# A change to a kernel

A Trainium2 kernel in raw Bass. Each change is traced through the code before it is run; then its result is given, and at the end why.

## The inputs

From the reference program:

~~~python
kernel_name = 'mk_vit_tower_postln_d1_tok_img768_r4_ba472e'
~~~

The reference program's inputs, by name, type and shape:

~~~text
x: float32 [16, 3, 112, 112]
L0_tok_W: float32 [192, 768]
L0_tok_b: float32 [192]
L0_attn_Wq: float32 [192, 192]
L0_attn_Wk: float32 [192, 192]
L0_attn_Wv: float32 [192, 192]
L0_attn_Wu: float32 [192, 192]
L0_attn_Wg: float32 [36, 192]
L0_attn_Wo: float32 [192, 192]
L0_attn_prior_mu: float32 [1, 1, 12, 16]
L0_attn_prior_log_tau: float32 [1, 1, 12, 1]
L0_ffn_gate_weight: float32 [16, 192]
L0_ffn_Wg: float32 [16, 768, 192]
L0_ffn_Wu: float32 [16, 768, 192]
L0_ffn_Wd: float32 [16, 192, 768]
L0_ffn_Ws_g: float32 [384, 192]
L0_ffn_Ws_u: float32 [384, 192]
L0_ffn_Ws_d: float32 [192, 384]
~~~

## The kernel

This version passes the check below. Parts that the changes do not touch are left out, as marked.

~~~python
from contextlib import ExitStack
import concourse.bass as bass
from concourse import mybir
ALU = mybir.AluOpType
ACT = mybir.ActivationFunctionType
AX_X = mybir.AxisListType.X
F32 = mybir.dt.float32
I32 = mybir.dt.int32
U32 = mybir.dt.uint32
F32R = mybir.dt.float32r
IMAGES, PATCH, SIDE = 16, 16, 7
L = SIDE * SIDE
TOKENS = IMAGES * L
PIX = 3 * PATCH * PATCH
D = 192
H, DH = 12, 16
TT = 2 * L
NT = TOKENS // TT
KX = PIX // 128
DK = D // 2
E = 16
CAP = -(-TOKENS * 2 // E)
F = 4 * D
FK = F // 128
FS = F // 2
FSK = FS // 128
HALF = TOKENS // 2
ROUNDS = -(-CAP // 8)
YT = 112
NY = TOKENS // YT
CH = 256
NCH = F // CH
G6 = 6
EPS = 1e-5
RING = 4
SMALL = 4
C_ID, C_TRI, C_REV = 0, 128, 128 + TT
C_COS = C_REV + CAP
C_SIN = C_COS + DH
C_HM = C_SIN + DH
C_T = C_HM + G6
C_RT = C_T + 1
C_ONE = C_RT + 1
C_N = C_ONE + 128
P_B, P_MU, P_TAU, P_N = 0, D, 2 * D, 2 * D + H
QK, VU = 2 * D, 2 * D + 2 * H
def build(nc, x, w_patch, w_proj, w_o, params, consts, w_gate, w_gu, w_d, ws_gu, ws_d, out):
    h1_dram = nc.dram_tensor("h1_rows", (TOKENS, D), F32, kind="Internal").ap()
    y_dram = nc.dram_tensor("y_rows", (TOKENS, D), F32, kind="Internal").ap()
    with ExitStack() as ctx:
        def sb(name, shape, dt=F32):
            return ctx.enter_context(nc.sbuf_tensor(name, shape, dt))
        def sem(name):
            return ctx.enter_context(nc.semaphore(name))
        bank = [ctx.enter_context(nc.psum_tensor(f"bank{i}", [128, 512], F32)) for i in range(8)]
        cst = sb("cst", [128, C_N])
        wgate_sb = sb("wgate_sb", [DK, 2, 2 * E])
        h1 = sb("h1", [TT, NT, D])
        h1T = sb("h1T", [DK, 2, TOKENS])
        wgu_sb = sb("wgu_sb", [DK, 2, 2, 2 * F])
        wd_sb = sb("wd_sb", [128, RING, FK, D])
        wsgu_sb = sb("wsgu_sb", [DK, 2, 2 * FS])
        wsd_sb = sb("wsd_sb", [128, FSK, D])
        silu_s = sb("silu_s", [128, 2, HALF])
        hsT = sb("hsT", [128, FSK, TOKENS])
        attention = ctx.enter_context(ExitStack())
        def sa(name, shape, dt=F32):
            return attention.enter_context(nc.sbuf_tensor(name, shape, dt))
        par = sa("par", [TT, P_N])
        wo_sb = sa("wo_sb", [DK, 2, D])
        h0 = sa("h0", [TT, NT, D])
        qk = sa("qk", [TT, NT, QK])
# ... lines 73 to 87 left out
        def sproj(name, shape, dt=F32):
            return projections.enter_context(nc.sbuf_tensor(name, shape, dt))
# ... lines 90 to 104 left out
        pT = sa("pT", [TT, 2, H * TT])
        mix = sa("mix", [TT, 2, H * 3 * DH])
        o_sum = sa("o_sum", [TT, 2, D])
        o_att = sa("o_att", [TT, SMALL, D])
        o_sq = sa("o_sq", [TT, 2, D])
        o_var = sa("o_var", [TT, SMALL, 3 * H])
        o_n = sa("o_n", [TT, SMALL, D])
        oT = sa("oT", [DK, 2, 2 * TT])
        r1 = sa("r1", [TT, SMALL, D])
        bn1 = sa("bn1", [TT, SMALL, 6])
        mv1 = sa("mv1", [TT, SMALL, 4])
        attention.close()
        w_hi = sb("w_hi", [DK, 2, 2, 2 * F], F32R)
        w_lo = sb("w_lo", [DK, 2, 2, 2 * F], F32R)
        rank_in = sb("rank_in", [64, HALF])
        top_val = sb("top_val", [48, 8 * ROUNDS])
        top_idx = sb("top_idx", [48, 8 * ROUNDS], U32)
        top_row = sb("top_row", [48, CAP])
        top_T = sb("top_T", [CAP, 2, 48])
        pick = sb("pick", [CAP, 5, E])
        row_i = sb("row_i", [CAP, E], I32)
        score = sb("score", [CAP, E])
        xg = sb("xg", [CAP, RING, D])
        x_hi = sb("x_hi", [DK, 2, 2 * CAP], F32R)
        x_lo = sb("x_lo", [DK, 2, 2 * CAP], F32R)
        silu_g = sb("silu_g", [CAP, NCH, CH])
        hid = sb("hid", [CAP, 2, F])
        hidT = sb("hidT", [128, FK, CAP])
        o_exp = sb("o_exp", [CAP, 2, D])
        y_base = sb("y_base", [TT, 2, NT, D])
        y = sb("y", [YT, NY, D])
        bn2 = sb("bn2", [YT, NY, 6])
        mv2 = sb("mv2", [YT, NY, 2])
        std2 = sb("std2", [YT, 3, NY])
        y_n = sb("y_n", [YT, NY, D])
        consts_in, wp_in, proj_in, rest_in = (sem(n) for n in ("consts_in", "wp_in", "proj_in", "rest_in"))
        x_in = [sem(f"x_in{j}") for j in range(NT)]
        h1_out = sem("h1_out")
        embed_done, h0_ready, h0T_psum, h0T_ready = (sem(n) for n in (
            "embed_done", "h0_ready", "h0T_psum", "h0T_ready"))
# ... lines 145 to 159 left out
        ws_in = sem("ws_in")
        wgu_in = [sem(f"wgu_in{n}") for n in range(2)]
        wd_in = [sem(f"wd_in{n}") for n in range(RING)]
        xg_in = [sem(f"xg_in{n}") for n in range(RING)]
        logit_psum, logit_ready, shared_gu, silu_s_ready, hs_ready, top_ready, top_psum, topT_ready, rev_psum = (
            sem(n) for n in ("logit_psum", "logit_ready", "shared_gu", "silu_s_ready", "hs_ready", "top_ready",
                             "top_psum", "topT_ready", "rev_psum"))
        pick_ready, row_ready, score_ready, shared_y, base_ready, base_added, base_out, y_add, y_in = (
            sem(n) for n in ("pick_ready", "row_ready", "score_ready", "shared_y", "base_ready", "base_added",
                             "base_out", "y_add", "y_in"))
        x_psum, x_hi_ready, x_lo_ready, w_hi_ready, w_lo_ready, w_lo0_ready = (sem(n) for n in (
            "x_psum", "x_hi_ready", "x_lo_ready", "w_hi_ready", "w_lo_ready", "w_lo0_ready"))
        gu_done, silu_ready, h_ready, turn_a, turn_b, turned_a, turned_b, down_done, out_ready = (
# ... lines 173 to 175 left out
        v_order, p_order = sem("v_order"), sem("p_order")
        ident = cst[:, C_ID:C_ID + 128]
        tri = cst[0:TT, C_TRI:C_TRI + TT]
        rev = cst[0:CAP, C_REV:C_REV + CAP]
        ones_row = cst[0:1, C_ONE:C_ONE + TT]
        def heads(ap, n=H):
            return ap.rearrange("p (h e) -> p h e", h=n)
        def spread_q(eng, j, g):
            eng.wait_ge(qkT_ready, j + 1)
            if j >= 2:
                eng.wait_ge(score_done, 4 * (j - 1))
            return eng.tensor_tensor(q_exp[:, j % 2, g, :].rearrange("p (h t) -> p h t", h=G6),
                                     qkT[:, j % 2, g * TT:(g + 1) * TT].rearrange("p (o t) -> p o t", o=1)
                                     .broadcast_to([DK, G6, TT]),
                                     cst[0:DK, C_HM:C_HM + G6].rearrange("p (h o) -> p h o", o=1)
                                     .broadcast_to([DK, G6, TT]), ALU.mult)
        def over_experts(eng, step):
            for e in range(RING - 1):
                step(e, e)
            with eng.Fori(0, E // RING - 1) as i:
                for k in range(RING - 1, 2 * RING - 1):
                    step(i * RING + k, k % RING)
            for e in range(E - 1, E + 1):
                step(e, e % RING)
        def known(e, least=None, most=None):
            return not isinstance(e, int) or ((least is None or e >= least) and (most is None or e <= most))
        block = ctx.enter_context(nc.Block())
        @block.sync
        def _(sp):
            sp.dma_start(wp_sb[:, :], w_patch).then_inc(wp_in, 16)
            for j in range(NT):
                sp.dma_start(x_sb[:, j, :], x[j]).then_inc(x_in[j], 16)
                if j == 0:
                    sp.dma_start(wproj_sb[:, :, :], w_proj).then_inc(proj_in, 16)
            sp.dma_start(wo_sb[:, :, :], w_o).then_inc(wo_in, 16)
            sp.dma_start(wgate_sb[:, :, :], w_gate).then_inc(rest_in, 16)
            sp.dma_start(wsgu_sb[:, :, :], ws_gu).then_inc(ws_in, 16)
            sp.dma_start(wsd_sb[:, :, :], ws_d).then_inc(ws_in, 16)
            for e in range(2):
                sp.dma_start(wgu_sb[:, e, :, :], w_gu[e]).then_inc(wgu_in[e], 16)
            for e in range(RING):
                sp.dma_start(wd_sb[:, e, :, :], w_d[e]).then_inc(wd_in[e], 16)
            for j in range(NT):
                sp.wait_ge(h1_ready, j + 1)
                sp.dma_start(h1_dram[j * TT:(j + 1) * TT, :], h1[:, j, :]).then_inc(h1_out, 16)
            sp.wait_ge(base_added, 1)
            sp.dma_start(y_dram.rearrange("(j p) d -> p j d", j=NT), y_base[:, 1, :, :]).then_inc(base_out, 16)
            def load_gu(e, k):
                sp.wait_ge(w_lo_ready, (e - 2) * NCH if known(e, 3) else 0)
                sp.dma_start(wgu_sb[:, k % 2, :, :], w_gu[e]).then_inc(wgu_in[k % 2], 16)
            def load_d(e, k):
                sp.wait_ge(down_done, e - RING + 1)
                sp.dma_start(wd_sb[:, k, :, :], w_d[e]).then_inc(wd_in[k], 16)
            sp.wait_ge(w_lo0_ready, 1)
            sp.dma_start(wgu_sb[:, 0, :, :], w_gu[2]).then_inc(wgu_in[0], 16)
            load_gu(3, 3)
            with sp.Fori(0, E // RING - 1) as i:
                for k in range(RING):
                    load_gu(i * RING + RING + k, k)
                    load_d(i * RING + RING + k, k)
            sp.wait_ge(y_add, 16 * E)
            sp.dma_start(y[:, :, :], y_dram.rearrange("(p t) d -> p t d", t=NY)).then_inc(y_in, 16)
            out_rows = out.rearrange("(p t) d -> p t d", t=NY)
            for part in (slice(0, 4), slice(4, NY)):
                sp.wait_ge(y_norm, part.stop)
                sp.dma_start(out_rows[:, part, :], y_n[:, part, :]).then_inc(y_out, 16)
            sp.wait_ge(y_out, 32)
        @block.tensor
        def _(pe):
            def embed(j):
                pe.wait_ge(x_in[j], 16)
                if j >= 2:
                    pe.wait_ge(h0_ready, j - 1)
                for c in range(KX):
                    last = pe.matmul(bank[j % 2][0:TT, 0:D], x_sb[:, j, c * TT:(c + 1) * TT],
                                     wp_sb[:, c * D:(c + 1) * D], start=(c == 0), stop=(c == KX - 1))
                last.then_inc(embed_done, 1)
            def turn_h0(j):
                pe.wait_ge(h0_ready, j + 1)
                if j >= 1:
                    pe.wait_ge(h0T_ready, j)
                for c in range(2):
                    last = pe.transpose(bank[2][0:DK, c * TT:(c + 1) * TT], h0[:, j, c * DK:(c + 1) * DK],
                                        ident[0:TT, 0:TT])
                last.then_inc(h0T_psum, 1)
            def project(j):
# ... lines 262 to 265 left out
                for b, c0, n, done in ((3, 0, QK, qk_psum), (4, QK, VU, vug_psum)):
                    b += 3 * (j % 2)
                    parts = [(x, w, c) for c in range(2)
                             for x, w in ((h0T_hi, wproj_hi), (h0T_hi, wproj_lo), (h0T_lo, wproj_hi))]
                    for m, (x, w, c) in enumerate(parts):
                        last = pe.matmul(bank[b][0:TT, 0:n], x[:, j % 2, c * TT:(c + 1) * TT], w[:, c, c0:c0 + n],
                                         start=(m == 0), stop=(m == len(parts) - 1))
                    last.then_inc(done, 1)
            def sum_u(j):
                pe.wait_ge(vug_ready, j + 1)
                if j >= 1:
                    pe.wait_ge(s_ready, j)
                pe.matmul(bank[5][0:TT, 0:D], tri, vug[:, j, D:2 * D], start=True, stop=False)
                pe.matmul(bank[5][0:TT, 0:D], ones_row, mu_row[:, :], start=False, stop=True).then_inc(usum_done, 1)
# ... lines 280 to 295 left out
            def turn_qk(j):
                if j < 1:
                    pe.wait_ge(qk_read, NT)
                pe.wait_ge(qk_ready, j + 1)
                if j >= 1:
                    pe.wait_ge(qkT_ready, j)
                for c in range(4):
                    last = pe.transpose(bank[3][0:DK, c * TT:(c + 1) * TT], qk[:, j, c * DK:(c + 1) * DK],
                                        ident[0:TT, 0:TT])
                last.then_inc(qkT_psum, 1)
            def scores(j):
                pe.wait_ge(qkT_ready, j + 1)
                if j == 0:
                    pe.wait_ge(h0_ready, NT)
                for g in range(4):
                    pe.wait_ge(q_exp_ready if g < 2 else q_exp_pool, j + 1)
                    n = 4 * j + g
                    if n >= 2:
                        pe.wait_ge(p_ready, n - 1)
                    pe.matmul(bank[n % 2][0:TT, 0:3 * TT], qkT[:, j % 2, (2 + g // 2) * TT:(3 + g // 2) * TT],
                              q_exp[:, j % 2, g // 2, (g % 2) * 3 * TT:(g % 2 + 1) * 3 * TT],
                              start=True, stop=True).then_inc(score_done, 1)
# ... lines 318 to 331 left out
            def turn_o(j):
                pe.wait_ge(on_ready, j + 1)
                if j >= 1:
                    pe.wait_ge(oT_ready, j)
                for c in range(2):
                    last = pe.transpose(bank[6][0:DK, c * TT:(c + 1) * TT], o_n[:, j % SMALL, c * DK:(c + 1) * DK],
                                        ident[0:TT, 0:TT])
                last.then_inc(oT_psum, 1)
            def project_o(j):
                pe.wait_ge(oT_ready, j + 1)
                if j >= 1:
                    pe.wait_ge(r1_ready, j)
                for c in range(2):
                    last = pe.matmul(bank[7][0:TT, 0:D], oT[:, j % 2, c * TT:(c + 1) * TT], wo_sb[:, c, :],
                                     start=(c == 0), stop=(c == 1))
                last.then_inc(wo_done, 1)
            def turn_h1(j):
                pe.wait_ge(h1_ready, j + 1)
                if j >= 1:
                    pe.wait_ge(h1T_ready, j)
                for c in range(2):
                    last = pe.transpose(bank[2][0:DK, c * TT:(c + 1) * TT], h1[:, j, c * DK:(c + 1) * DK],
                                        ident[0:TT, 0:TT])
                last.then_inc(h1T_psum, 1)
            def shared(m):
                n, f = divmod(m, FSK)
                if m >= 2:
                    pe.wait_ge(hs_ready, m - 1)
                for b, f0 in ((0, f * 128), (3, FS + f * 128)):
                    for c in range(2):
                        last = pe.matmul(bank[b + m % 2][:, 0:HALF], wsgu_sb[:, c, f0:f0 + 128],
                                         h1T[:, c, n * HALF:(n + 1) * HALF], start=(c == 0), stop=(c == 1))
                last.then_inc(shared_gu, 1)
            turn_qk(0)
            pe.wait_ge(s_all, 1)
            pe.transpose(bank[5][0:NT * H, 0:TT], es_s[:, 1, :], ident[0:TT, 0:TT]).then_inc(sT_psum, 1)
            scores(0)
            turn_qk(1)
            pe.wait_ge(sT_exp, 1)
            pe.transpose(bank[7][0:TT, 0:NT * H], sT[:, 2, :], ident[0:NT * H, 0:NT * H]).then_inc(es_psum, 1)
            scores(1)
            turn_qk(2)
# ... lines 374 to 407 left out
                    last = pe.matmul(bank[6 + j % 2][0:TT, 0:D], hsT[:, f, j * TT:(j + 1) * TT], wsd_sb[:, f, :],
                                     start=(f == 0), stop=(f == FSK - 1))
                last.then_inc(shared_y, 1)
            pe.wait_ge(top_ready, 1)
            pe.transpose(bank[5][0:CAP, 0:48], top_val[:, 0:CAP], ident[0:48, 0:48])
            pe.transpose(bank[5][0:CAP, 48:96], top_row[:, :], ident[0:48, 0:48]).then_inc(top_psum, 1)
            pe.wait_ge(topT_ready, 1)
            pe.matmul(bank[2][0:CAP, 0:2 * E], rev, top_T[:, :, 32:48], start=True, stop=True).then_inc(rev_psum, 1)
            def turn_x(e, k):
                pe.wait_ge(xg_in[k], (e - k) * (16 // RING) + 16)
                if known(e, 1):
                    pe.wait_ge(x_lo_ready, e)
                for c in range(2):
                    last = pe.transpose(bank[6][0:DK, c * CAP:(c + 1) * CAP], xg[:, k, c * DK:(c + 1) * DK],
                                        ident[0:CAP, 0:CAP])
                last.then_inc(x_psum, 1)
            def gate_up(e, k, c):
                if known(e, 1):
                    pe.wait_ge(h_ready, e * NCH - NCH + c + 1)
                    pe.wait_ge(w_lo_ready, e * NCH - NCH + c + 1)
                parts = [(x, w, n) for n in range(2) for x, w in ((x_hi, w_hi), (x_hi, w_lo), (x_lo, w_hi))]
                for m, (x, w, n) in enumerate(parts):
                    last = pe.matmul(bank[c][0:CAP, 0:2 * CH], x[:, k % 2, n * CAP:(n + 1) * CAP],
                                     w[:, k % 2, n, c * 2 * CH:(c + 1) * 2 * CH],
                                     start=(m == 0), stop=(m == len(parts) - 1))
                last.then_inc(gu_done, 1)
            def turn_hidden(e, k, tiles, b, done):
                for n, c in enumerate(tiles):
                    last = pe.transpose(bank[b][:, n * CAP:(n + 1) * CAP], hid[:, k % 2, c * 128:(c + 1) * 128],
                                        ident[0:CAP, 0:CAP])
                last.then_inc(done, 1)
            def step(e, k):
                last_k = (k - 1) % RING
                if known(e, None, E - 1):
                    pe.wait_ge(x_lo_ready, e + 1)
                    gate_up(e, k, 0)
                if known(e, None, E - 2):
                    turn_x(e + 1, (k + 1) % RING)
                if known(e, 1):
                    pe.wait_ge(h_ready, e * NCH)
                    turn_hidden(e - 1, last_k, range(4, FK), 4, turn_b)
                if known(e, None, E - 1):
                    gate_up(e, k, 1)
                if known(e, 1):
                    pe.wait_ge(wd_in[last_k], (e - 1 - last_k) * (16 // RING) + 16)
                    pe.wait_ge(turned_a, e)
                    pe.wait_ge(turned_b, e)
                    if known(e, 2):
                        pe.wait_ge(out_ready, e - 1)
                    for c in range(FK):
                        last = pe.matmul(bank[5][0:CAP, 0:D], hidT[:, c, :], wd_sb[:, last_k, c, :],
                                         start=(c == 0), stop=(c == FK - 1))
                    last.then_inc(down_done, 1)
                if known(e, None, E - 1):
                    gate_up(e, k, 2)
                    pe.wait_ge(h_ready, e * NCH + 2)
                    turn_hidden(e, k, range(4), 3, turn_a)
            pe.wait_ge(base_ready, NT)
            turn_x(0, 0)
            pe.wait_ge(w_lo0_ready, 1)
            pe.wait_ge(row_ready, 1)
            over_experts(pe, step)
        @block.scalar
        def _(act):
            act.dma_start(cst[:, :], consts).then_inc(consts_in, 16)
            act.dma_start(par[:, :], params).then_inc(consts_in, 16)
            def copy_qkT(j):
                act.wait_ge(qkT_psum, j + 1)
                if j >= 2:
                    act.wait_ge(score_done, 4 * (j - 1))
                act.copy(qkT[:, j % 2, :], bank[3][0:DK, 0:4 * TT]).then_inc(qkT_ready, 1)
            act.wait_ge(tau_clip, 1)
            act.activation(tau[:, 1, :], tau[:, 0, :], ACT.Exp).then_inc(tau_exp, 1)
            def upper_h0T(j):
                act.wait_ge(h0T_psum, j + 1)
                if j >= 2:
                    act.wait_ge(vug_psum, j - 1)
                act.copy(h0T_hi[:, j % 2, :], bank[2][0:DK, 0:2 * TT]).then_inc(h0T_hi_ready, 1)
            def projected(j):
                act.wait_ge(vug_psum, j + 1)
                act.copy(vug[:, j, :], bank[4 + 3 * (j % 2)][0:TT, 0:VU]).then_inc(vug_ready, 1)
                act.wait_ge(qk_ready, j + 1)
                if j >= 2:
                    act.wait_ge(n2_ready, j - 1)
                act.activation(squares[:, j % 2, :], qk[:, j, :], ACT.Square).then_inc(sq_ready, 1)
            act.wait_ge(wv_ready, 2)
            act.copy(wproj_hi[:, :, :], wproj_sb[:, :, :]).then_inc(wproj_hi_ready, 1)
            for j in range(NT):
                upper_h0T(j)
# ... lines 497 to 510 left out
            def square_o(j):
                act.wait_ge(att_ready, j + 1)
                if j >= 2:
                    act.wait_ge(ovar_ready, j - 1)
                act.activation(o_sq[:, j % 2, :], o_att[:, j % SMALL, :], ACT.Square).then_inc(osq_ready, 1)
            def root_o(j):
                act.wait_ge(ovar_ready, j + 1)
                act.activation(o_var[:, j % SMALL, H:2 * H], o_var[:, j % SMALL, 0:H], ACT.Sqrt).then_inc(ostd_ready, 1)
            def copy_oT(j):
                act.wait_ge(oT_psum, j + 1)
                if j >= 2:
                    act.wait_ge(wo_done, j - 1)
                act.copy(oT[:, j % 2, :], bank[6][0:DK, 0:2 * TT]).then_inc(oT_ready, 1)
            def root_r(j):
                act.wait_ge(r1_var, j + 1)
                act.activation(mv1[:, j % SMALL, 2:3], mv1[:, j % SMALL, 1:2], ACT.Sqrt).then_inc(r1_std, 1)
            def copy_h1T(j):
                act.wait_ge(h1T_psum, j + 1)
                act.copy(h1T[:, :, j * TT:(j + 1) * TT],
                         bank[2][0:DK, 0:2 * TT].rearrange("p (c t) -> p c t", c=2)).then_inc(h1T_ready, 1)
            def silu_shared(m):
                act.wait_ge(shared_gu, m + 1)
                if m >= 2:
                    act.wait_ge(hs_ready, m - 1)
                act.activation(silu_s[:, m % 2, :], bank[m % 2][:, 0:HALF], ACT.Silu).then_inc(silu_s_ready, 1)
# ... lines 536 to 543 left out
                if 0 <= i - 5 < NT:
                    root_r(i - 5)
                if 0 <= i - 3 < NT:
                    copy_oT(i - 3)
                if 0 <= i - 6 < NT:
                    copy_h1T(i - 6)
            act.wait_ge(logit_psum, 1)
            act.copy(rank_in[:, :], bank[5][0:64, 0:HALF]).then_inc(logit_ready, 1)
            def split_hi(e, k, c):
                if known(e, 2):
                    act.wait_ge(gu_done, (e - 2) * NCH + c + 1)
                cols = slice(c * 2 * CH, (c + 1) * 2 * CH)
                act.copy(w_hi[:, k % 2, :, cols], wgu_sb[:, k % 2, :, cols]).then_inc(w_hi_ready, 1)
            act.wait_ge(wgu_in[0], 16)
            for m in range(2 * FSK):
                silu_shared(m)
                if m < NCH:
                    split_hi(0, 0, m)
            for j in range(NT):
                act.wait_ge(shared_y, j + 1)
                act.copy(y_base[:, 0, j, :], bank[6 + j % 2][0:TT, 0:D]).then_inc(base_ready, 1)
            act.wait_ge(top_psum, 1)
            act.copy(top_T[:, :, :].rearrange("p a b -> p (a b)"), bank[5][0:CAP, 0:96]).then_inc(topT_ready, 1)
            act.wait_ge(pick_ready, 1)
            act.activation(score[:, :], pick[:, 0, :], ACT.Sigmoid).then_inc(score_ready, 1)
            def x_upper(e, k):
                act.wait_ge(x_psum, e + 1)
                if known(e, 2):
                    act.wait_ge(gu_done, (e - 1) * NCH)
                act.copy(x_hi[:, k % 2, :], bank[6][0:DK, 0:2 * CAP]).then_inc(x_hi_ready, 1)
            def silu_gate(e, k, c):
                act.wait_ge(gu_done, e * NCH + c + 1)
                if known(e, 1):
                    act.wait_ge(h_ready, e * NCH - NCH + c + 1)
                act.activation(silu_g[:, c, :], bank[c][0:CAP, 0:CH], ACT.Silu).then_inc(silu_ready, 1)
            def step(e, k):
                nxt = (k + 1) % RING
                if known(e, None, E - 1):
                    silu_gate(e, k, 0)
                if known(e, None, E - 2):
                    x_upper(e + 1, nxt)
                    act.wait_ge(wgu_in[nxt % 2], (e + 1 - nxt % 2) * 8 + 16)
                if known(e, 1):
                    act.wait_ge(turn_b, e)
                    act.copy(hidT[:, 4:FK, :].rearrange("p a b -> p (a b)"), bank[4][:, 0:2 * CAP]).then_inc(turned_b, 1)
                if known(e, None, E - 2):
                    split_hi(e + 1, nxt, 0)
                if known(e, None, E - 1):
                    silu_gate(e, k, 1)
                if known(e, None, E - 2):
                    split_hi(e + 1, nxt, 1)
                if known(e, None, E - 1):
                    silu_gate(e, k, 2)
                    act.wait_ge(turn_a, e + 1)
                    if known(e, 1):
                        act.wait_ge(down_done, e)
                    act.copy(hidT[:, 0:4, :].rearrange("p a b -> p (a b)"), bank[3][:, 0:4 * CAP]).then_inc(turned_a, 1)
                if known(e, None, E - 2):
                    split_hi(e + 1, nxt, 2)
            x_upper(0, 0)
            over_experts(act, step)
# ... lines 605 to 607 left out
        def _(pool):
            pool.wait_ge(wproj_hi_ready, 1)
            pool.tensor_tensor(wproj_lo[:, :, :], wproj_sb[:, :, :], wproj_hi[:, :, :].bitcast(F32), ALU.subtract)\
                .then_inc(wproj_lo_ready, 1)
            for j in range(NT):
                pool.wait_ge(qk_read, j + 1)
                pool.tensor_tensor(qk[:, j, :], rope_a[:, j % 2, :], rope_b[:, j % 2, :], ALU.add)\
                    .then_inc(qk_ready, 1)
            def spread_v(j):
                if j >= 2:
                    pool.wait_ge(att_psum, 2 * (j - 1))
                v = heads(vug[:, j, 0:D])
                for c in range(3):
                    last = pool.tensor_tensor(
                        v3[:, j % 2, 0:H * 3 * DH].rearrange("p (h c e) -> p h c e", h=H, c=3)[:, :, c, :], v,
                        vcoef[:, j * H:(j + 1) * H, c:c + 1].broadcast_to([TT, H, DH]), ALU.mult)
                last.then_inc(v3_ready, 1)
            def sum_mix(j):
                pool.wait_ge(mix_ready, 2 * (j + 1))
                m = mix[:, j % 2, :].rearrange("p (h c e) -> p h c e", h=H, c=3)
                pool.tensor_tensor(heads(o_sum[:, j % 2, :]), m[:, :, 0, :], m[:, :, 1, :], ALU.add)\
                    .then_inc(p_order, 1)
                pool.wait_ge(p_order, j + 1)
                if j >= SMALL:
                    pool.wait_ge(on_ready, j - SMALL + 1)
                pool.tensor_tensor(heads(o_att[:, j % SMALL, :]), heads(o_sum[:, j % 2, :]), m[:, :, 2, :], ALU.add)\
                    .then_inc(att_ready, 1)
            def expand_q(j):
                spread_q(pool, j, 1).then_inc(q_exp_pool, 1)
            expand_q(0)
            pool.memset(v3[:, :, H * 3 * DH:], 0.0).then_inc(v3_zero, 1)
            expand_q(1)
            pool.wait_ge(vcoef_ready, 1)
            spread_v(0)
            spread_v(1)
            for j in range(NT):
                if j + 2 < NT:
                    expand_q(j + 2)
                sum_mix(j)
                if j + 2 < NT:
                    spread_v(j + 2)
            pool.wait_ge(w_hi_ready, NCH)
            pool.tensor_tensor(w_lo[:, 0, :, :], wgu_sb[:, 0, :, :], w_hi[:, 0, :, :].bitcast(F32), ALU.subtract)\
                .then_inc(w_lo0_ready, 1)
            pool.wait_ge(h1_out, 16 * NT)
            pool.wait_ge(row_ready, 1)
            def gather(e):
                k = e % RING
                pool.indirect_dma_start(xg[:, k, :], None, h1_dram,
                                        bass.IndirectOffsetOnAxis(ap=row_i[:, e:e + 1], axis=0)).then_inc(xg_in[k], 16)
            for e in range(RING):
                gather(e)
            pool.wait_ge(base_ready, NT)
            pool.tensor_tensor(y_base[:, 1, :, :], y_base[:, 0, :, :], h1[:, :, :], ALU.add).then_inc(base_added, 1)
            pool.wait_ge(base_out, 16)
            for e in range(E):
                if e + RING < E:
                    pool.wait_ge(x_psum, e + 1)
                    gather(e + RING)
                pool.wait_ge(out_ready, e + 1)
                if e >= 1:
                    pool.wait_ge(y_add, 16 * e)
                pool.indirect_dma_start(y_dram, bass.IndirectOffsetOnAxis(ap=row_i[:, e:e + 1], axis=0),
                                        o_exp[:, e % 2, :], None, compute_op=ALU.add).then_inc(y_add, 16)
        @block.vector
        def _(dve):
            order = [0]
            def link(ins):
                order[0] += 1
                ins.then_inc(v_order, 1)
                dve.wait_ge(v_order, order[0])
# ... lines 679 to 682 left out
            link(dve.tensor_tensor(heads(mu_row[:, :]), heads(par[0:1, P_MU:P_MU + D]),
                                   tau[0:1, 1, :].rearrange("p (h o) -> p h o", o=1).broadcast_to([1, H, DH]), ALU.mult))
            link(dve.tensor_scalar(tau[:, 0, :], tau[:, 1, :], cst[0:TT, C_T:C_T + 1], -float(DH) ** 0.5, ALU.add, ALU.mult))
            dve.reciprocal(tau[:, 2, :], tau[:, 0, :]).then_inc(tau_ready, 1)
            dve.wait_ge(proj_in, 16)
            for c in range(2):
# ... lines 689 to 691 left out
                dve.tensor_tensor(wv, wv, wv_mean[:, c, :].rearrange("p (h o) -> p h o", o=1)
                                  .broadcast_to([DK, H, DH]), ALU.subtract).then_inc(wv_ready, 1)
            dve.tensor_copy(tau[:, 1, :], tau[:, 1, :]).then_inc(tau_ready, 1)
            def add_bias(j):
                dve.wait_ge(embed_done, j + 1)
                dve.tensor_tensor(h0[:, j, :], bank[j % 2][0:TT, 0:D], par[:, P_B:P_B + D], ALU.add)\
                    .then_inc(h0_ready, 1)
            def lower_h0T(j):
                dve.wait_ge(h0T_hi_ready, j + 1)
                dve.tensor_tensor(h0T_lo[:, j % 2, :], bank[2][0:DK, 0:2 * TT], h0T_hi[:, j % 2, :].bitcast(F32),
                                  ALU.subtract).then_inc(h0T_ready, 1)
            def rope(j):
                dve.wait_ge(qk_psum, j + 1)
# ... lines 705 to 715 left out
                dve.tensor_tensor(b[:, :, hd:DH], src[:, :, 0:hd],
                                  sin[:, :, hd:DH].broadcast_to([TT, 2 * H, hd]), ALU.mult).then_inc(qk_read, 1)
            def sum_squares(j):
                dve.wait_ge(sq_ready, j + 1)
                dve.tensor_reduce(norm2[:, j, :], squares[:, j % 2, :].rearrange("p (h e) -> p h e", e=DH),
                                  AX_X, ALU.add).then_inc(n2_ready, 1)
            def dot_u(j):
                dve.wait_ge(usum_done, j + 1)
                link(dve.tensor_tensor(u_bar[:, j % 2, :], bank[5][0:TT, 0:D], vug[:, j, D:2 * D], ALU.mult))
                dve.tensor_reduce(s_raw[:, j, :], heads(u_bar[:, j % 2, :]), AX_X, ALU.add).then_inc(s_ready, 1)
# ... lines 726 to 743 left out
            def expand_q(j):
                spread_q(dve, j, 0).then_inc(q_exp_ready, 1)
            def mask(j):
                if j >= 2:
                    dve.wait_ge(att_psum, 2 * (j - 1))
                for g in range(4):
                    n = 4 * j + g
                    dve.wait_ge(score_done, n + 1)
                    dve.tensor_tensor(pT[:, j % 2, g * 3 * TT:(g + 1) * 3 * TT].rearrange("p (h t) -> p h t", h=3),
                                      bank[n % 2][0:TT, 0:3 * TT].rearrange("p (h t) -> p h t", h=3),
                                      tri.rearrange("p (o t) -> p o t", o=1).broadcast_to([TT, 3, TT]),
                                      ALU.mult).then_inc(p_ready, 1)
# ... lines 756 to 762 left out
            dve.tensor_tensor(sT[:, 1, :].rearrange("p (i l) -> p i l", i=2), sT_ps,
                              s_max[:, :].rearrange("p (i o) -> p i o", o=1).broadcast_to([NT * H, 2, L]),
                              ALU.subtract).then_inc(sT_sub, 1)
            mask(0)
            expand_q(1)
# ... lines 768 to 773 left out
            dve.wait_ge(es_ready, 1)
            def by_tile(ap):
                return ap.rearrange("p (j h) -> p j h", j=NT)
            dve.tensor_tensor(by_tile(vcoef[:, :, 0]), by_tile(es_s[:, 0, :]), rk, ALU.mult)
# ... lines 778 to 797 left out
            def combine(j):
                if j >= 2:
                    dve.wait_ge(att_ready, j - 1)
                for g in range(2):
                    dve.wait_ge(att_psum, 2 * j + g + 1)
                    n = G6 * 3
                    dve.tensor_tensor(mix[:, j % 2, g * n * DH:(g + 1) * n * DH].rearrange("p (h e) -> p h e", e=DH),
                                      bank[4 + g][0:TT, 0:n * DH].rearrange("p (h e) -> p h e", e=DH),
                                      coef[:, j * H + g * G6:j * H + (g + 1) * G6, :].rearrange("p h (c o) -> p (h c) o", o=1)
                                      .broadcast_to([TT, n, DH]), ALU.mult).then_inc(mix_ready, 1)
            def variance_o(j):
                dve.wait_ge(osq_ready, j + 1)
                link(dve.tensor_reduce(o_var[:, j % SMALL, 2 * H:3 * H], heads(o_sq[:, j % 2, :]), AX_X, ALU.add))
                dve.tensor_scalar(o_var[:, j % SMALL, 0:H], o_var[:, j % SMALL, 2 * H:3 * H], 1.0 / DH, EPS, ALU.mult, ALU.add)\
                    .then_inc(ovar_ready, 1)
            def normalise_o(j):
                dve.wait_ge(ostd_ready, j + 1)
                link(dve.reciprocal(o_var[:, j % SMALL, 2 * H:3 * H], o_var[:, j % SMALL, H:2 * H]))
                if j >= SMALL:
                    dve.wait_ge(oT_psum, j - SMALL + 1)
                dve.tensor_tensor(heads(o_n[:, j % SMALL, :]), heads(o_att[:, j % SMALL, :]),
                                  o_var[:, j % SMALL, 2 * H:3 * H].rearrange("p (h o) -> p h o", o=1)
                                  .broadcast_to([TT, H, DH]), ALU.mult).then_inc(on_ready, 1)
            def residual(j):
                dve.wait_ge(wo_done, j + 1)
                dve.tensor_tensor(r1[:, j % SMALL, :], bank[7][0:TT, 0:D], h0[:, j, :], ALU.add).then_inc(r1_ready, 1)
                dve.wait_ge(r1_ready, j + 1)
                link(dve.bn_stats(bn1[:, j % SMALL, :], r1[:, j % SMALL, :]))
                link(dve.bn_aggr(mv1[:, j % SMALL, 0:2], bn1[:, j % SMALL, :]))
                dve.tensor_scalar(mv1[:, j % SMALL, 1:2], mv1[:, j % SMALL, 1:2], EPS, None, ALU.add).then_inc(r1_var, 1)
            def normalise_r(j):
                dve.wait_ge(r1_std, j + 1)
                link(dve.reciprocal(mv1[:, j % SMALL, 3:4], mv1[:, j % SMALL, 2:3]))
                dve.tensor_scalar(h1[:, j, :], r1[:, j % SMALL, :], mv1[:, j % SMALL, 0:1], mv1[:, j % SMALL, 3:4],
                                  ALU.subtract, ALU.mult).then_inc(h1_ready, 1)
            def hidden_s(m):
                n, f = divmod(m, FSK)
                dve.wait_ge(silu_s_ready, m + 1)
                dve.tensor_tensor(hsT[:, f, n * HALF:(n + 1) * HALF], silu_s[:, m % 2, :], bank[3 + m % 2][:, 0:HALF],
                                  ALU.mult).then_inc(hs_ready, 1)
# ... lines 838 to 863 left out
            dve.wait_ge(rev_psum, 1)
            va, ia = top_T[:, 0, 0:E], top_T[:, 1, 0:E]
            vb, ib = bank[2][0:CAP, 0:E], bank[2][0:CAP, E:2 * E]
            dve.tensor_tensor(pick[:, 0, :], va, vb, ALU.max).then_inc(pick_ready, 1)
            dve.tensor_tensor(pick[:, 1, :], va, vb, ALU.is_ge)
            link(dve.tensor_tensor(pick[:, 2, :], ia, ib, ALU.subtract))
            link(dve.tensor_tensor(pick[:, 3, :], pick[:, 2, :], pick[:, 1, :], ALU.mult))
            link(dve.tensor_tensor(pick[:, 4, :], pick[:, 3, :], ib, ALU.add))
            dve.tensor_copy(row_i[:, :], pick[:, 4, :]).then_inc(row_ready, 1)
            dve.wait_ge(score_ready, 1)
            def x_lower(e, k):
                dve.wait_ge(x_hi_ready, e + 1)
                dve.tensor_tensor(x_lo[:, k % 2, :], bank[6][0:DK, 0:2 * CAP], x_hi[:, k % 2, :].bitcast(F32),
                                  ALU.subtract).then_inc(x_lo_ready, 1)
            def split_lo(e, k, c):
                dve.wait_ge(w_hi_ready, e * NCH + c + 1)
                cols = slice(c * 2 * CH, (c + 1) * 2 * CH)
                dve.tensor_tensor(w_lo[:, k % 2, :, cols], wgu_sb[:, k % 2, :, cols],
                                  w_hi[:, k % 2, :, cols].bitcast(F32), ALU.subtract).then_inc(w_lo_ready, 1)
            def gated(e, k, c):
                dve.wait_ge(silu_ready, e * NCH + c + 1)
                if c == 0 and known(e, 2):
                    dve.wait_ge(turn_b, e - 1)
                dve.tensor_tensor(hid[:, k % 2, c * CH:(c + 1) * CH], silu_g[:, c, :], bank[c][0:CAP, CH:2 * CH],
                                  ALU.mult).then_inc(h_ready, 1)
            def step(e, k):
                nxt = (k + 1) % RING
                if known(e, None, E - 1):
                    gated(e, k, 0)
                if known(e, None, E - 2):
                    x_lower(e + 1, nxt)
                    split_lo(e + 1, nxt, 0)
                if known(e, None, E - 1):
                    gated(e, k, 1)
                if known(e, None, E - 2):
                    split_lo(e + 1, nxt, 1)
                if known(e, 1):
                    dve.wait_ge(down_done, e)
                    if known(e, 3):
                        dve.wait_ge(y_add, 16 * (e - 2))
                    dve.tensor_scalar(o_exp[:, (k - 1) % 2, :], bank[5][0:CAP, 0:D], score[:, bass.ds(e - 1, 1)], None,
                                      ALU.mult).then_inc(out_ready, 1)
                if known(e, None, E - 1):
                    gated(e, k, 2)
                if known(e, None, E - 2):
                    split_lo(e + 1, nxt, 2)
            x_lower(0, 0)
            over_experts(dve, step)
# ... lines 912 to 921 left out
            for t in range(NY):
                dve.tensor_scalar(y_n[:, t, :], y[:, t, :], mv2[:, t, 0:1], std2[:, 2, t:t + 1],
                                  ALU.subtract, ALU.mult).then_inc(y_norm, 1)
def constants():
    import numpy as np
# ... lines 927 to 943 left out
def layouts(i):
    import numpy as np
    def halves(w):
        return w.reshape(2, DK, -1).transpose(1, 0, 2)
    a = {}
    p = i["x"].reshape(IMAGES, 3, SIDE, PATCH, SIDE, PATCH).transpose(0, 2, 4, 3, 5, 1).reshape(NT, TT, KX, 128)
    a["x"] = p.transpose(0, 3, 2, 1).reshape(NT, 128, KX * TT)
    a["w_patch"] = i["L0_tok_W"].T.reshape(KX, 128, D).transpose(1, 0, 2).reshape(128, KX * D)
    wg = i["L0_attn_Wg"].reshape(H, 3, D)
    a["w_proj"] = halves(np.concatenate([i["L0_attn_Wq"], i["L0_attn_Wk"], i["L0_attn_Wv"], i["L0_attn_Wu"],
                                         wg[:, 0], wg[:, 1]]).T)
    a["w_o"] = halves(i["L0_attn_Wo"].T)
    row = np.concatenate([i["L0_tok_b"], i["L0_attn_prior_mu"].reshape(-1), i["L0_attn_prior_log_tau"].reshape(-1)])
    a["params"] = np.broadcast_to(row, (TT, P_N))
    a["consts"] = constants()
    gate = i["L0_ffn_gate_weight"]
    a["w_gate"] = halves(np.concatenate([gate, gate]).T)
    wgu = np.stack([i["L0_ffn_Wg"].reshape(E, NCH, CH, D), i["L0_ffn_Wu"].reshape(E, NCH, CH, D)], axis=2)
    a["w_gu"] = wgu.reshape(E, 2 * F, 2, DK).transpose(0, 3, 2, 1)
    a["w_d"] = i["L0_ffn_Wd"].reshape(E, D, FK, 128).transpose(0, 3, 2, 1)
    a["ws_gu"] = halves(np.concatenate([i["L0_ffn_Ws_g"], i["L0_ffn_Ws_u"]]).T)
    a["ws_d"] = i["L0_ffn_Ws_d"].reshape(D, FSK, 128).transpose(2, 1, 0)
    return {k: np.ascontiguousarray(v) for k, v in a.items()}
def kernel(**inputs):
    import numpy as np
    from concourse import bacc
    from concourse.bass_utils import run_bass_kernel_spmd
    arrays = layouts({k: np.asarray(v) for k, v in inputs.items()})
    nc = bacc.Bacc("TRN2", target_bir_lowering=False, num_devices=1)
    args = [nc.dram_tensor(k, v.shape, mybir.dt.from_np(v.dtype), kind="ExternalInput").ap() for k, v in arrays.items()]
    out = nc.dram_tensor("out", (TOKENS, D), F32, kind="ExternalOutput").ap()
    build(nc, *args, out)
    r = run_bass_kernel_spmd(nc, [arrays], core_ids=[0])
    return r.results[0]["out"].reshape(IMAGES, L, D)
~~~

## The check

Each version is built for the chip and then run in the instruction-level simulator with its race detector on. The run must end, and the outputs must be finite and agree with the reference within bounds. A version can fail by a data race, a semaphore race, a deadlock, NaN or inf, wrong values, a read of memory that it has not written, or a refusal by the build. The simulator fills memory that was never written with NaN and refuses most reads of bytes that still belong to an earlier tile.

## Change 1, to the kernel above

~~~diff
--- before.py
+++ after.py
@@ -18,6 +18,7 @@
 NT = TOKENS // TT
 KX = PIX // 128
 DK = D // 2
+KA, KB = 128, D - 128
 E = 16
 CAP = -(-TOKENS * 2 // E)
 F = 4 * D
@@ -57,7 +58,8 @@
         wgate_sb = sb("wgate_sb", [DK, 2, 2 * E])
         h1 = sb("h1", [TT, NT, D])
         h1T = sb("h1T", [DK, 2, TOKENS])
-        wgu_sb = sb("wgu_sb", [DK, 2, 2, 2 * F])
+        wgu_sb = sb("wgu_sb", [KA, 2, 2 * F])
+        wgu_b = sb("wgu_b", [KB, 2, 2 * F])
         wd_sb = sb("wd_sb", [128, RING, FK, D])
         wsgu_sb = sb("wsgu_sb", [DK, 2, 2 * FS])
         wsd_sb = sb("wsd_sb", [128, FSK, D])
@@ -114,8 +116,9 @@
         bn1 = sa("bn1", [TT, SMALL, 6])
         mv1 = sa("mv1", [TT, SMALL, 4])
         attention.close()
-        w_hi = sb("w_hi", [DK, 2, 2, 2 * F], F32R)
-        w_lo = sb("w_lo", [DK, 2, 2, 2 * F], F32R)
+        w_hi = sb("w_hi", [KA, 2, 2 * F], F32R)
+        w_lo = sb("w_lo", [KA, 2, 2 * F], F32R)
+        w_b = sb("w_b", [2 * KB, 2, 2 * F], F32R)
         rank_in = sb("rank_in", [64, HALF])
         top_val = sb("top_val", [48, 8 * ROUNDS])
         top_idx = sb("top_idx", [48, 8 * ROUNDS], U32)
@@ -125,8 +128,8 @@
         row_i = sb("row_i", [CAP, E], I32)
         score = sb("score", [CAP, E])
         xg = sb("xg", [CAP, RING, D])
-        x_hi = sb("x_hi", [DK, 2, 2 * CAP], F32R)
-        x_lo = sb("x_lo", [DK, 2, 2 * CAP], F32R)
+        x_hi = sb("x_hi", [KA, 2, 2 * CAP], F32R)
+        x_lo = sb("x_lo", [KA, 2, 2 * CAP], F32R)
         silu_g = sb("silu_g", [CAP, NCH, CH])
         hid = sb("hid", [CAP, 2, F])
         hidT = sb("hidT", [128, FK, CAP])
@@ -212,7 +215,8 @@
             sp.dma_start(wsgu_sb[:, :, :], ws_gu).then_inc(ws_in, 16)
             sp.dma_start(wsd_sb[:, :, :], ws_d).then_inc(ws_in, 16)
             for e in range(2):
-                sp.dma_start(wgu_sb[:, e, :, :], w_gu[e]).then_inc(wgu_in[e], 16)
+                sp.dma_start(wgu_sb[:, e, :], w_gu[e, 0:KA, :]).then_inc(wgu_in[e], 16)
+                sp.dma_start(wgu_b[:, e, :], w_gu[e, KA:D, :]).then_inc(wgu_in[e], 16)
             for e in range(RING):
                 sp.dma_start(wd_sb[:, e, :, :], w_d[e]).then_inc(wd_in[e], 16)
             for j in range(NT):
@@ -221,13 +225,17 @@
             sp.wait_ge(base_added, 1)
             sp.dma_start(y_dram.rearrange("(j p) d -> p j d", j=NT), y_base[:, 1, :, :]).then_inc(base_out, 16)
             def load_gu(e, k):
-                sp.wait_ge(w_lo_ready, (e - 2) * NCH if known(e, 3) else 0)
-                sp.dma_start(wgu_sb[:, k % 2, :, :], w_gu[e]).then_inc(wgu_in[k % 2], 16)
+                sp.wait_ge(w_lo_ready, (e - 2) * 2 * NCH)
+                sp.dma_start(wgu_sb[:, k % 2, :], w_gu[e, 0:KA, :] if isinstance(e, int) else
+                             w_gu[bass.ds(e, 1), 0:KA, :].rearrange("o p n -> (o p) n")).then_inc(wgu_in[k % 2], 16)
+                sp.dma_start(wgu_b[:, k % 2, :], w_gu[e, KA:D, :] if isinstance(e, int) else
+                             w_gu[bass.ds(e, 1), KA:D, :].rearrange("o p n -> (o p) n")).then_inc(wgu_in[k % 2], 16)
             def load_d(e, k):
                 sp.wait_ge(down_done, e - RING + 1)
                 sp.dma_start(wd_sb[:, k, :, :], w_d[e]).then_inc(wd_in[k], 16)
-            sp.wait_ge(w_lo0_ready, 1)
-            sp.dma_start(wgu_sb[:, 0, :, :], w_gu[2]).then_inc(wgu_in[0], 16)
+            sp.wait_ge(w_lo0_ready, 2)
+            sp.dma_start(wgu_sb[:, 0, :], w_gu[2, 0:KA, :]).then_inc(wgu_in[0], 16)
+            sp.dma_start(wgu_b[:, 0, :], w_gu[2, KA:D, :]).then_inc(wgu_in[0], 16)
             load_gu(3, 3)
             with sp.Fori(0, E // RING - 1) as i:
                 for k in range(RING):
@@ -417,18 +425,18 @@
                 pe.wait_ge(xg_in[k], (e - k) * (16 // RING) + 16)
                 if known(e, 1):
                     pe.wait_ge(x_lo_ready, e)
-                for c in range(2):
-                    last = pe.transpose(bank[6][0:DK, c * CAP:(c + 1) * CAP], xg[:, k, c * DK:(c + 1) * DK],
-                                        ident[0:CAP, 0:CAP])
-                last.then_inc(x_psum, 1)
+                pe.transpose(bank[6][0:KA, 0:CAP], xg[:, k, 0:KA], ident[0:CAP, 0:CAP])
+                pe.transpose(bank[6][0:2 * KB, CAP:2 * CAP],
+                             xg[:, k, KA:D].rearrange("p (o n) -> p o n", o=1).broadcast_to([CAP, 2, KB]),
+                             ident[0:CAP, 0:CAP]).then_inc(x_psum, 1)
             def gate_up(e, k, c):
                 if known(e, 1):
                     pe.wait_ge(h_ready, e * NCH - NCH + c + 1)
-                    pe.wait_ge(w_lo_ready, e * NCH - NCH + c + 1)
-                parts = [(x, w, n) for n in range(2) for x, w in ((x_hi, w_hi), (x_hi, w_lo), (x_lo, w_hi))]
-                for m, (x, w, n) in enumerate(parts):
-                    last = pe.matmul(bank[c][0:CAP, 0:2 * CH], x[:, k % 2, n * CAP:(n + 1) * CAP],
-                                     w[:, k % 2, n, c * 2 * CH:(c + 1) * 2 * CH],
+                    pe.wait_ge(w_lo_ready, (e * NCH - NCH + c + 1) * 2)
+                parts = ((x_hi, 0, w_hi), (x_hi, 0, w_lo), (x_lo, 0, w_hi), (x_hi, CAP, w_b), (x_lo, CAP, w_b))
+                for m, (x, x0, w) in enumerate(parts):
+                    last = pe.matmul(bank[c][0:CAP, 0:2 * CH], x[:, k % 2, x0:x0 + CAP],
+                                     w[:, k % 2, c * 2 * CH:(c + 1) * 2 * CH],
                                      start=(m == 0), stop=(m == len(parts) - 1))
                 last.then_inc(gu_done, 1)
             def turn_hidden(e, k, tiles, b, done):
@@ -464,7 +472,7 @@
                     turn_hidden(e, k, range(4), 3, turn_a)
             pe.wait_ge(base_ready, NT)
             turn_x(0, 0)
-            pe.wait_ge(w_lo0_ready, 1)
+            pe.wait_ge(w_lo0_ready, 2)
             pe.wait_ge(row_ready, 1)
             over_experts(pe, step)
         @block.scalar
@@ -553,8 +561,9 @@
                 if known(e, 2):
                     act.wait_ge(gu_done, (e - 2) * NCH + c + 1)
                 cols = slice(c * 2 * CH, (c + 1) * 2 * CH)
-                act.copy(w_hi[:, k % 2, :, cols], wgu_sb[:, k % 2, :, cols]).then_inc(w_hi_ready, 1)
-            act.wait_ge(wgu_in[0], 16)
+                act.copy(w_hi[:, k % 2, cols], wgu_sb[:, k % 2, cols])
+                act.copy(w_b[0:KB, k % 2, cols], wgu_b[:, k % 2, cols]).then_inc(w_hi_ready, 1)
+            act.wait_ge(wgu_in[0], 32)
             for m in range(2 * FSK):
                 silu_shared(m)
                 if m < NCH:
@@ -570,7 +579,7 @@
                 act.wait_ge(x_psum, e + 1)
                 if known(e, 2):
                     act.wait_ge(gu_done, (e - 1) * NCH)
-                act.copy(x_hi[:, k % 2, :], bank[6][0:DK, 0:2 * CAP]).then_inc(x_hi_ready, 1)
+                act.copy(x_hi[:, k % 2, :], bank[6][0:KA, 0:2 * CAP]).then_inc(x_hi_ready, 1)
             def silu_gate(e, k, c):
                 act.wait_ge(gu_done, e * NCH + c + 1)
                 if known(e, 1):
@@ -582,7 +591,7 @@
                     silu_gate(e, k, 0)
                 if known(e, None, E - 2):
                     x_upper(e + 1, nxt)
-                    act.wait_ge(wgu_in[nxt % 2], (e + 1 - nxt % 2) * 8 + 16)
+                    act.wait_ge(wgu_in[nxt % 2], (e + 1 - nxt % 2) * 16 + 32)
                 if known(e, 1):
                     act.wait_ge(turn_b, e)
                     act.copy(hidT[:, 4:FK, :].rearrange("p a b -> p (a b)"), bank[4][:, 0:2 * CAP]).then_inc(turned_b, 1)
@@ -647,7 +656,10 @@
                 if j + 2 < NT:
                     spread_v(j + 2)
             pool.wait_ge(w_hi_ready, NCH)
-            pool.tensor_tensor(w_lo[:, 0, :, :], wgu_sb[:, 0, :, :], w_hi[:, 0, :, :].bitcast(F32), ALU.subtract)\
+            pool.tensor_tensor(w_b[KB:2 * KB, 0, :], wgu_b[:, 0, :], w_b[0:KB, 0, :].bitcast(F32), ALU.subtract)\
+                .then_inc(w_lo0_ready, 1)
+            pool.wait_ge(w_lo0_ready, 1)
+            pool.tensor_tensor(w_lo[:, 0, :], wgu_sb[:, 0, :], w_hi[:, 0, :].bitcast(F32), ALU.subtract)\
                 .then_inc(w_lo0_ready, 1)
             pool.wait_ge(h1_out, 16 * NT)
             pool.wait_ge(row_ready, 1)
@@ -873,13 +885,15 @@
             dve.wait_ge(score_ready, 1)
             def x_lower(e, k):
                 dve.wait_ge(x_hi_ready, e + 1)
-                dve.tensor_tensor(x_lo[:, k % 2, :], bank[6][0:DK, 0:2 * CAP], x_hi[:, k % 2, :].bitcast(F32),
+                dve.tensor_tensor(x_lo[:, k % 2, :], bank[6][0:KA, 0:2 * CAP], x_hi[:, k % 2, :].bitcast(F32),
                                   ALU.subtract).then_inc(x_lo_ready, 1)
             def split_lo(e, k, c):
                 dve.wait_ge(w_hi_ready, e * NCH + c + 1)
                 cols = slice(c * 2 * CH, (c + 1) * 2 * CH)
-                dve.tensor_tensor(w_lo[:, k % 2, :, cols], wgu_sb[:, k % 2, :, cols],
-                                  w_hi[:, k % 2, :, cols].bitcast(F32), ALU.subtract).then_inc(w_lo_ready, 1)
+                dve.tensor_tensor(w_lo[:, k % 2, cols], wgu_sb[:, k % 2, cols],
+                                  w_hi[:, k % 2, cols].bitcast(F32), ALU.subtract).then_inc(w_lo_ready, 1)
+                dve.tensor_tensor(w_b[KB:2 * KB, k % 2, cols], wgu_b[:, k % 2, cols],
+                                  w_b[0:KB, k % 2, cols].bitcast(F32), ALU.subtract).then_inc(w_lo_ready, 1)
             def gated(e, k, c):
                 dve.wait_ge(silu_ready, e * NCH + c + 1)
                 if c == 0 and known(e, 2):
@@ -959,7 +973,7 @@
     gate = i["L0_ffn_gate_weight"]
     a["w_gate"] = halves(np.concatenate([gate, gate]).T)
     wgu = np.stack([i["L0_ffn_Wg"].reshape(E, NCH, CH, D), i["L0_ffn_Wu"].reshape(E, NCH, CH, D)], axis=2)
-    a["w_gu"] = wgu.reshape(E, 2 * F, 2, DK).transpose(0, 3, 2, 1)
+    a["w_gu"] = wgu.reshape(E, 2 * F, D).transpose(0, 2, 1)
     a["w_d"] = i["L0_ffn_Wd"].reshape(E, D, FK, 128).transpose(0, 3, 2, 1)
     a["ws_gu"] = halves(np.concatenate([i["L0_ffn_Ws_g"], i["L0_ffn_Ws_u"]]).T)
     a["ws_d"] = i["L0_ffn_Ws_d"].reshape(D, FSK, 128).transpose(2, 1, 0)
~~~

### Trace

1. Hunks in order.
- Constants: KA = 128, KB = 64.
- Buffers: `wgu_sb` becomes [128, 2, 1536], and `wgu_b` [64, 2, 1536] is new. `w_hi` and `w_lo` become [128, 2, 1536], and `w_b` [128, 2, 1536] is new. `x_hi` and `x_lo` become 128 partitions.
- SP: two DMAs per expert on `wgu_in[k % 2]`, waits on `w_lo_ready` scaled by 2, and `w_lo0_ready` now awaited at 2.
- PE: `turn_x` writes bank 6 as two 128-row blocks. `gate_up` has five parts.
- ACT: two copies per `split_hi`, with wgu waits of 32. `x_upper` reads 128 rows.
- Pool: two subtractions, with two increments of `w_lo0_ready`.
- DVE: `x_lower` on 128 rows; two subtractions per `split_lo`, each incrementing.
- Host: `w_gu` becomes [E, 192, 1536].

2. Arithmetic and layout. `wgu.reshape(E, 2 * F, D).transpose(0, 2, 1)` places feature d on row d. Rows 0..127 go to `wgu_sb` and rows 128..191 to `wgu_b`. `turn_x` turns `xg[:, k, 0:KA]` into bank 6 columns 0..97, and features 128..191 twice into rows 0..63 and 64..127 of columns 98..195. `w_b` holds the high part in rows 0..63 and the low part in rows 64..127. Part `(x_hi, CAP, w_b)` thus gives x_hi·w_hi + x_hi·w_lo for the tail, and `(x_lo, CAP, w_b)` gives x_lo·w_hi plus the small x_lo·w_lo. The first three parts give the usual three products for features 0..127. The sum is complete, nothing is counted twice, and `start` is on m = 0 only. The values agree with the old form.

3. Is all of `x_hi` written from written PSUM? `bank[6][0:KA, 0:2 * CAP]` is 128 rows by 196 columns. The two transposes cover columns 0:98 and 98:196 on all 128 rows. The increment sits on the second; the Trainium skill states that matmuls start and complete in program order, so it covers both. Bank 6 was last read for `shared_y` by ACT, and `pe.wait_ge(base_ready, NT)` precedes `turn_x(0, 0)`. Later rewrites wait `x_lo_ready >= e`, after both readers. No gap.

4. Is the stationary or moving read in the second transpose legal? The operand is [98, 2, 64] with step 0 on the middle dimension: partition in dim 0, then element steps, 128 elements. The output is [128, 98]. Dim 0 alone carries partitions, as the hardware wants, and a repeated source element does no harm on a read. The retained `top_T[:, :, 32:48]` shows a three-dimensional matmul operand against a flat output. What the builder's `transpose` does with a 3-D input is not printed; nothing shown rejects it.

5. The wgu semaphores. Expert 0: two DMAs give `wgu_in[0]` = 32, and ACT waits 32 before `split_hi(0, 0, m)`. For n = e + 1 the wait is (n − n%2)·16 + 32. n = 1: 32. n = 2: 64. n = 4 (e = 3, k = 3, nxt = 0): 96, with loads 0, 2, 4 totalling 96. n = 15: 14·16 + 32 = 256, the eighth load of slot 1, 8·32. Each wait needs the full total of both DMAs. Can increments of a later load fill an earlier wait? Load 2 is issued after `w_lo0_ready >= 2`, which follows Pool's wait on `w_hi_ready`, which follows ACT's wait at 32. Load 3 waits (3 − 2)·6 = 6, all of expert 1's splits, which follow ACT's wait on `wgu_in[1]`. Load 15 waits 78 = 13·6, expert 13's end. The stream is never more than one load ahead of its wait, so the count is unambiguous.

6. WAR on `wgu_sb` and `wgu_b`. Reaching a multiple of 6 in `w_lo_ready` means expert e − 2's last `w_b` subtraction has completed, and the DVE is a strict FIFO. ACT's reads precede through `w_hi_ready`. For slot 0's first use, both Pool subtractions must finish for value 2. Dropping the old `else 0` branch changes nothing: the only integer call is e = 3, with 6.

7. Does `w_hi_ready` cover the first of ACT's two copies? `act.copy(w_hi...)` has no increment; the increment is on the following `w_b` copy. The Trainium skill states that ScalarE's queue is strict FIFO, and the two copies write different buffers, so neither needs the other. The wait on the second copy's completion therefore stands after the first. Pool's wait at NCH = 3 covers slot 0 entirely.

8. WAR and RAW on `w_b`. `split_hi(e, k, c)` for e >= 2 waits `gu_done >= (e − 2)·3 + c + 1`, so `gate_up` of e − 2 at c has read column block c of `w_b`. That matmul itself waited for the low half: `w_lo0_ready` 2 for expert 0, and `(e * NCH - NCH + c + 1) * 2` thereafter. For e = 1, c = 0 the wait is 2, meaning both subtractions of column block 0. For e = 15, c = 2 it is 45·2 = 90, the final total. The low half written by DVE waits `w_hi_ready`, which carries ACT's wait on `gu_done`. Closed.

9. Partition-shifted writes: `w_b[KB:2 * KB, ...]` starts at 64 while both inputs start at 0. Two SBUF inputs in one quadrant avoid the Vector engine hang condition. The output's start is a quadrant boundary and spans 64 rows. On Pool the same shift is used once; does Pool handle output partitions other than its inputs'? The Trainium skill gives each core its native 16 partitions for ordinary work and also warns about reading what another core wrote; it does not forbid the shift outright. Pool's second subtraction reads `wgu_sb` and `w_hi`, neither written by Pool, and the wait on `w_lo0_ready` sits between. This stays a residual legality risk.

10. Symbolic DMA source: `w_gu[bass.ds(e, 1), 0:KA, :].rearrange("o p n -> (o p) n")`. Dim o has size 1, so the merged dimension has 128 rows of step 1536, or 64 for the tail. The shape matches `wgu_sb[:, k % 2, :]`. Whether the merge of a size-1 dimension is accepted rests on the library, and no printed line refuses it.

11. Space and overlay. `wgu_sb` plus `wgu_b` is 12,288 + 12,288 bytes per partition, equal to the old 24,576. The three w buffers are 36,864 against 49,152, so usage falls. Buffers after `attention.close()` move down and overlay other attention tensors. The first write there is `rank_in`, after `logit_psum` and after ACT's loop ending in `copy_h1T` for every tile; h1 for all tiles follows every attention reader. The logit lines themselves are left out. `w_hi` and `w_b` are written after that on ACT's queue, and Pool, DVE and PE uses follow from it.

12. Weighing. Counts, byte owners and reuse orders all close. The riskiest new access is the write of `w_b[KB:2 * KB]` beside matmuls reading `w_b`, closed by `pe.wait_ge(w_lo_ready, (e * NCH - NCH + c + 1) * 2)` together with ACT's wait on `gu_done`. What is left is builder acceptance of the broadcast transpose, the Pool shift and the size-1 merge, none shown to fail. The forecast is a pass.

Verdict before the run: it passes the check (chance of passing: 77 in 100).

### Result

The version was refused by the build.

~~~text
AssertionError: matmul: the stationary operand (lhsT) lowers to [[768, 98], [0, 2], [1, 64]], which must be a [K, M] pattern with exactly one free dimension (got 3 dims including the partition dim); slice or rearrange lhsT so its free dims merge (the compiler back end: "RHS AP can only have one free dimension")
  line 989, in kernel: build(nc, *args, out)
  line 251, in build: @block.tensor
  line 474, in _: turn_x(0, 0)
  line 429, in turn_x: pe.transpose(bank[6][0:2 * KB, CAP:2 * CAP],
~~~

## Trying a fix

The build refuses the stationary operand of the second transpose in `turn_x`, first reached at `turn_x(0, 0)`. Its pattern `[[768, 98], [0, 2], [1, 64]]` is `xg[:, k, KA:D]` broadcast: a partition row of RING·D = 768 elements over CAP = 98 partitions, a copy dimension of step 0, then KB = 64 features. Step 0 cannot merge with the unit step, so two free dimensions remain where one is allowed. Change 1's `.broadcast_to([CAP, 2, KB])` set this off; the three-dimensional `top_T` operand that step 4 cites is a moving one. A repair must still place features 128..191 in both halves of columns 98..195. Two plain transposes to rows 0 and 64 do so without another buffer or engine. No other printed stationary operand carries a broadcast.

~~~diff
--- before.py
+++ after.py
@@ -427,7 +427,8 @@
                     pe.wait_ge(x_lo_ready, e)
                 pe.transpose(bank[6][0:KA, 0:CAP], xg[:, k, 0:KA], ident[0:CAP, 0:CAP])
-                pe.transpose(bank[6][0:2 * KB, CAP:2 * CAP],
-                             xg[:, k, KA:D].rearrange("p (o n) -> p o n", o=1).broadcast_to([CAP, 2, KB]),
-                             ident[0:CAP, 0:CAP]).then_inc(x_psum, 1)
+                for b in range(2):
+                    last = pe.transpose(bank[6][b * KB:(b + 1) * KB, CAP:2 * CAP], xg[:, k, KA:D],
+                                        ident[0:CAP, 0:CAP])
+                last.then_inc(x_psum, 1)
             def gate_up(e, k, c):
                 if known(e, 1):
~~~

Each stationary operand is now 98 by 64 with one free dimension, and the outputs fill all 128 rows of columns 98..195. The last transpose still gives the single `x_psum` increment, so no count moves. New is an output starting at partition 64, a quadrant boundary that the Trainium skill on TensorE permits as a column tile. The symbolic `w_gu` slice and Pool's write from rows 0 to row 64 have not yet been built, so a hidden second refusal remains possible. Chance of passing: 80 in 100.

The patched version was refused by the build.

~~~text
DOES NOT COMPILE: (Matmult: I-905)Source Kernel "kernel:"File "kernel.py",line 430 [INTERNAL_ERROR] [NCC_IBIR151] PSUM partition on transpose matrix multiplication outputs must be 0, got partition 64 instead!
[cut]
~~~

### A second try, on top of the first

The first fault is gone, since the stationary operand is accepted, but the patch fell short. The message, cut in its library frames, refuses line 430: a transpose's PSUM output must start at partition 0, and the iteration `b = 1` starts at KB = 64. So the repeat can come neither from a step 0 in the operand nor from a shifted output; it has to lie in the data before the transpose. `h1_dram` can hold it: rows of D + KB = 256 values, with features 128..191 stored again in columns 192..255. The gather then fills wider `xg` rows, and `xg[:, k, KA:D + KB]` is one plain [98, 128] operand for an output at partition 0. Two DMAs per tile raise the `h1_out` total to 32 · NT. A plain matmul by `ident` would keep the shifted output; this form avoids it.

~~~diff
--- before.py
+++ after.py
@@ -47,5 +47,5 @@
 QK, VU = 2 * D, 2 * D + 2 * H
 def build(nc, x, w_patch, w_proj, w_o, params, consts, w_gate, w_gu, w_d, ws_gu, ws_d, out):
-    h1_dram = nc.dram_tensor("h1_rows", (TOKENS, D), F32, kind="Internal").ap()
+    h1_dram = nc.dram_tensor("h1_rows", (TOKENS, D + KB), F32, kind="Internal").ap()
     y_dram = nc.dram_tensor("y_rows", (TOKENS, D), F32, kind="Internal").ap()
     with ExitStack() as ctx:
@@ -128,5 +128,5 @@
         row_i = sb("row_i", [CAP, E], I32)
         score = sb("score", [CAP, E])
-        xg = sb("xg", [CAP, RING, D])
+        xg = sb("xg", [CAP, RING, D + KB])
         x_hi = sb("x_hi", [KA, 2, 2 * CAP], F32R)
         x_lo = sb("x_lo", [KA, 2, 2 * CAP], F32R)
@@ -222,5 +222,6 @@
             for j in range(NT):
                 sp.wait_ge(h1_ready, j + 1)
-                sp.dma_start(h1_dram[j * TT:(j + 1) * TT, :], h1[:, j, :]).then_inc(h1_out, 16)
+                sp.dma_start(h1_dram[j * TT:(j + 1) * TT, 0:D], h1[:, j, :]).then_inc(h1_out, 16)
+                sp.dma_start(h1_dram[j * TT:(j + 1) * TT, D:D + KB], h1[:, j, KA:D]).then_inc(h1_out, 16)
             sp.wait_ge(base_added, 1)
             sp.dma_start(y_dram.rearrange("(j p) d -> p j d", j=NT), y_base[:, 1, :, :]).then_inc(base_out, 16)
@@ -427,8 +428,6 @@
                     pe.wait_ge(x_lo_ready, e)
                 pe.transpose(bank[6][0:KA, 0:CAP], xg[:, k, 0:KA], ident[0:CAP, 0:CAP])
-                for b in range(2):
-                    last = pe.transpose(bank[6][b * KB:(b + 1) * KB, CAP:2 * CAP], xg[:, k, KA:D],
-                                        ident[0:CAP, 0:CAP])
-                last.then_inc(x_psum, 1)
+                pe.transpose(bank[6][0:2 * KB, CAP:2 * CAP], xg[:, k, KA:D + KB],
+                             ident[0:CAP, 0:CAP]).then_inc(x_psum, 1)
             def gate_up(e, k, c):
                 if known(e, 1):
@@ -663,5 +662,5 @@
             pool.tensor_tensor(w_lo[:, 0, :], wgu_sb[:, 0, :], w_hi[:, 0, :].bitcast(F32), ALU.subtract)\
                 .then_inc(w_lo0_ready, 1)
-            pool.wait_ge(h1_out, 16 * NT)
+            pool.wait_ge(h1_out, 32 * NT)
             pool.wait_ge(row_ready, 1)
             def gather(e):
~~~

Both transposes now read one contiguous run of 128 columns and write from partition 0, which meets both refusals. Pool's wait for 32 · NT = 256 is the full total of the sixteen row DMAs, so each gather reads finished rows. `xg` grows by 1,024 bytes per partition, less than change 1 freed. The Pool shift and the race detector's view of the new buffers are still untried; they weigh more than the edits themselves. Chance of passing: 82 in 100.

The patched version passed the check.

The run confirms, in the simulator and not on a chip, that the widened rows build and give right values with no race reported. The patch cures the fault and keeps the five-part `gate_up`; it costs 64 extra values per row and eight more DMAs. "it has to lie in the data" is too strong: the try itself names a plain matmul by `ident`, which no run tested. No hunk was tested alone.

## Why change 1 failed

One build rule decides this: a stationary operand has one free dimension, stated by the first message. The second message's rule, that a transpose's PSUM output starts at partition 0, decided only the first try; change 1 kept both outputs at partition 0. The Trainium skill's TensorE page supplies the role: `out = in.T @ identity` against `lhsT.T @ rhs` makes a transpose's data stationary. Before the change, `xg[:, k, c * DK:(c + 1) * DK]` was one run, written to `bank[6][0:DK, ...]`, which met both.

On a chip. The build refuses this version, so no program exists and nothing reaches a chip.

The trace in hindsight. Step 4 went wrong. It wrote the pattern down correctly as "[98, 2, 64] with step 0 on the middle dimension" and then closed with "nothing shown rejects it".

Its precedent does not fit. In `pe.matmul(bank[2][0:CAP, 0:2 * E], rev, top_T[:, :, 32:48], ...)` the three-dimensional operand is third, the moving one, while the stationary operand `rev` is flat. The heading "stationary or moving" shows that the role was never settled, though the skill's two formulas settle it. Printed stationary operands such as `x[:, k % 2, x0:x0 + CAP]` and `hid[:, k % 2, c * 128:(c + 1) * 128]` each have one free dimension. That hints at the limit that the first message states.

Step 12 named the broadcast transpose as residual, yet ranked the `w_b` reuse as riskiest. The other residuals, the Pool shift in step 9 and the size-1 merge in step 10, stand unchanged in the patched version, which passed the check.

The first try met the same kind of gap: a start at a column tile that suits a matmul was taken to suit a transpose.

To carry over. When a transpose or matmul operand becomes a broadcast or multi-dimensional view, settle whether it is the stationary operand, then check by its steps that its free dimensions merge into one. A multi-dimensional moving operand elsewhere is no precedent for it. Keep a transpose's PSUM output at partition 0; a start that suits a matmul is no precedent either.
